# A change to a kernel

A Trainium2 kernel in raw Bass. Each change is traced through the code before it is run; then its result is given, and at the end why.

## The inputs

From the reference program:

~~~python
kernel_name = 'mk_seq_postln_d1_jaxref_r4_981e43'
~~~

The reference program's inputs, by name, type and shape:

~~~text
L0_attn_x: float32 [32, 512, 256]
L0_attn_W_attn: float32 [256, 512]
L0_attn_b_attn: float32 [512]
L0_attn_W_k2: float32 [256, 256]
L0_attn_b_k2: float32 [256]
L0_attn_W_proj: float32 [256, 256]
L0_attn_b_proj: float32 [256]
L0_ffn_router_indices: int32 [512, 2]
L0_ffn_routing_weights: float32 [512, 8]
L0_ffn_gate_up_proj: float32 [8, 256, 512]
L0_ffn_gate_up_proj_bias: float32 [8, 512]
L0_ffn_down_proj: float32 [8, 256, 256]
L0_ffn_down_proj_bias: float32 [8, 256]
~~~

## The kernel

This version passes the check below. Parts that the changes do not touch are left out, as marked.

~~~python
from contextlib import ExitStack
import numpy as np
import concourse.bass as bass
from concourse import mybir
F32 = mybir.dt.float32
F32R = mybir.dt.float32r
BF16 = mybir.dt.bfloat16
I32 = mybir.dt.int32
ALU = mybir.AluOpType
ACT = mybir.ActivationFunctionType
P = 128
HEADS, HEAD_DIM = 16, 16
GROUP = 4
GROUPS = HEADS // GROUP
UNITS = 2 * GROUPS
SLOTS = 10
LEAD = 5
HIGH, LOW = 0, 1
PARTS_Q = (HIGH, HIGH, LOW)
PARTS_K = (HIGH, LOW, HIGH)
TERMS = len(PARTS_Q)
SCORE_ROWS = TERMS * HEAD_DIM
MAX_PARTS = 2
SIDES, SIDE = 2, 64
MASKED = -1e30
LN_EPS = 1e-5
HUGE = 3e38
SWIGLU_ALPHA, LIMIT = 1.702, 7.0
KEY_BANKS = [[(h, 0, 0)] for h in range(4)] + [[(h, 3, 0), (h, 1, 128)] for h in range(4)] + [
    [(0, 2, 0), (2, 2, 256)], [(1, 2, 0), (3, 2, 256)]]
BANK_OF = {(h, kb): (n, col) for n, parts in enumerate(KEY_BANKS) for h, kb, col in parts}
MAX_BANKS = [[(h, 3, 0)] for h in (1, 0, 3, 2)] + [[(h, 2, 0), (h, 0, 384)] for h in (1, 0, 3, 2)] + [
    [(1, 1, 0), (3, 1, 256)], [(0, 1, 0), (2, 1, 256)]]
MAX_BEFORE = [sum(len(b) for b in MAX_BANKS[:n]) for n in range(SLOTS + 1)]
TRIANGLES = [(512, 2, 1), (512, 2, 1), (512, 2, 2), (512, 2, 2), (256, 4, 1)]
PIECES = {(7, 7): ("k", 0, 0), (0, 7): ("q", 0, 1), (1, 7): ("k", 1, 2), (2, 7): ("q", 1, 3),
          (4, 7): ("k2", 0, 4), (5, 7): ("k2", 1, 5)}
N_PIECES = len(PIECES)
RING, KEY_DEPTH, MAX_DEPTH, JUNK = 6, 3, 3, 2
RUNS = {0: (0, 1, 2), 3: (3, 4), 5: (5, 6, 7), 8: (8, 9)}
FFN_SLOTS = (3, 4, 5, 7, 8, 9)
USUAL = {"proj": ((3, 7), (6, 7)), "added": ((4, 2), (7, 0)), "stats": ((5, 2), (6, 2), (8, 2), (9, 2)),
         "var": ((10, 3),), "guess": ((10, 4),), "refine": ((10, 5),), "apply": ((11, 6), (11, 7), (12, 6), (13, 6)), "store": ((13, 9),)}
LAST = {"proj": ((3, 7), (4, 7)), "added": ((3, 9), (4, 9)), "stats": ((4, 1), (4, 3), (5, 1), (5, 2)),
        "var": ((5, 3),), "guess": ((5, 4),), "refine": ((5, 5),), "apply": ((5, 7), (5, 8), (5, 9), (6, 0)), "store": ((6, 1),)}
def piece_ending(place, slot, ahead, batches):
    if (place, slot) not in PIECES:
        return None
    kind, hf, turn = PIECES[place, slot]
    b = ahead + (2 if place == UNITS - 1 else 1)
    return (kind, hf, b, N_PIECES * b + turn) if 0 <= b < batches else None
def build_layer(nc, x, x_turned, w_attn, b_qk, w_k2, w_proj, b_proj,
                router_indices, routing_weights, w_up, b_up, w_down, b_down, out):
    batches, tokens, width = x.shape
    blocks = tokens // P
    halves = width // P
    pairs = HEADS // SIDES
    pairs_half = pairs // halves
    experts, _, inter2 = w_up.shape
    inter = inter2 // 2
# ... lines 61 to 66 left out
    with ctx:
        def sb(name, shape, dt=F32):
            return ctx.enter_context(nc.sbuf_tensor(name, shape, dt))
        def ps(name, cols):
            return ctx.enter_context(nc.psum_tensor(name, [P, cols], F32))
        def sem(name):
            return ctx.enter_context(nc.semaphore(name))
        ident = sb("ident", [P, P])
        wq = [sb(f"wq_{part}", [P, halves, 2 * halves, P], F32R) for part in "hl"]
        wk2 = [sb(f"wk2_{part}", [P, halves, halves, P], F32R) for part in "hl"]
        wp = [sb(f"wp_{part}", [P, halves, width], F32R) for part in "hl"]
        bias_qk = sb("bias_qk", [P, 3 * halves])
        bias2 = sb("bias2", [P, width])
        stacks_at = nc.sbuf_base
        stack_q = [sb(f"stack_q{i}", [P, pairs, tokens], F32R) for i in range(2)]
        stack_k = [sb(f"stack_k{i}", [P, pairs, tokens], F32R) for i in range(2)]
        stack_k2 = [sb(f"stack_k2{i}", [P, pairs, tokens], F32R) for i in range(2)]
        prob_at = nc.sbuf_base
        prob = [sb(f"prob{i}", [P, 1024]) for i in range(RING)]
        wq_full = nc.alloc_sbuf_tensor_at("wq_full", [P, halves, 2 * halves, P], F32, offset=prob_at)
        wk2_full = nc.alloc_sbuf_tensor_at("wk2_full", [P, halves, halves, P], F32, offset=prob_at + pairs * tokens)
        wp_full = nc.alloc_sbuf_tensor_at("wp_full", [P, halves, width], F32, offset=prob_at + 3 * pairs * tokens)
        row_ones = [nc.alloc_sbuf_tensor_at(f"row_ones{a}", [P, 3], F32, offset=prob_at + 2 * pairs * tokens + 32 * a) for a in range(2)]
        value1 = sb("value1", [P, blocks, HEADS, HEAD_DIM + 1])
        value2 = sb("value2", [P, blocks, HEADS, HEAD_DIM + 1])
# ... lines 92 to 94 left out
        y_second = [sb(f"y_second{i}", [P, blocks, GROUP, HEAD_DIM]) for i in range(2)]
        y_t = [sb(f"y_t_{part}", [P, halves, tokens], F32R) for part in "hl"]
        x_full_at = nc.sbuf_base
        x_full = sb("x_full", [P, halves, tokens])
        x_t = [sb(f"x_t_{part}", [P, halves, tokens], F32R) for part in "hl"]
        heads_t = sb("heads_t", [P, tokens])
        part_f = sb("part_f", [P, tokens])
        part_h = [sb(f"part_h{i}", [P, tokens], F32R) for i in range(2)]
        part_l = [sb(f"part_l{i}", [P, tokens], F32R) for i in range(2)]
        max_cols = [sb(f"max_cols{i}", [P, 2, SIDES, pairs, blocks]) for i in range(2)]
        neg_f = sb("neg_f", [64, P])
        neg_h = sb("neg_h", [64, P], F32R)
# ... lines 107 to 117 left out
        shift = sb("shift", [P, blocks])
        x1_routed = nc.alloc_sbuf_tensor_at("x1_routed", [P, blocks, width], F32, offset=x_full_at)
        score_t = [ps(f"score_t{i}", 512) for i in range(KEY_DEPTH)]
        score = [ps(f"score{i}", 512) for i in range(MAX_DEPTH)]
# ... lines 122 to 125 left out
        s_stack = {(kind, hf): sem(f"s_stack_{kind}{hf}") for kind in ("q", "k", "k2") for hf in range(halves)}
        s_maxrow = [sem(f"s_maxrow{i}") for i in range(2)]
        s_const, s_empty, s_ones, s_bias, s_wsplit, s_wpsplit = (
            sem(f"s_{n}") for n in ("const", "empty", "ones", "bias", "wsplit", "wpsplit"))
# ... lines 130 to 136 left out
        s_mask, s_split, s_xsplit, s_ysplit, s_value2, s_added, s_biased, s_ln = (
            sem(f"s_{n}") for n in ("mask", "split", "xsplit", "ysplit", "value2", "added", "biased", "ln"))
# ... lines 139 to 148 left out
        GATE, UP, DOWN = range(3)
        def over_stack(name, stack, first, shape, dt=F32):
            at = stacks_at + (2 * stack + spare) * pairs * tokens * 4 + 4 * first
            return nc.alloc_sbuf_tensor_at(name, [P, *shape], dt, offset=at)[:, :] if len(shape) == 1 else \
                nc.alloc_sbuf_tensor_at(name, [P, *shape], dt, offset=at)[:, :, :]
        Q, K, K2 = range(3)
        weight_cols = halves * (inter2 + width)
# ... lines 156 to 176 left out
        EXPERTS_FROM, PER_EXPERT = 10, 6
# ... lines 178 to 184 left out
        def up_of(time):
            i = step_at.get(time, 0) - EXPERTS_FROM
            ex, k = divmod(i, PER_EXPERT)
            if i < 0 or ex >= experts or k not in (0, 1, 2, 4):
                return None
            k = (0, 1, 2, None, 3)[k]
            return ex, k // 2, k % 2
        def down_of(time):
            i = step_at.get(time, 0) - EXPERTS_FROM
            ex, k = divmod(i, PER_EXPERT)
            return (ex - 1, (k - 3) // 2) if i >= PER_EXPERT and k in (3, 5) else None
        times = range(SLOTS * (-UNITS - 2), SLOTS * end + tail)
        NORMS = batches + 1
        TWICE_SCALE, TWICE_EPS = 1.0 + LN_EPS, LN_EPS * LN_EPS
        def due(what, time):
            for b in range(max(0, time // SLOTS // UNITS - 2), min(batches, time // SLOTS // UNITS)):
                for n, (u, slot) in enumerate((LAST if b == batches - 1 else USUAL)[what]):
                    if time == SLOTS * (UNITS * (b + 1) + u) + slot:
                        return b, n
            return None
        def unit_parts(unit):
            return unit // UNITS, unit % UNITS // GROUPS, unit % GROUPS
# ... lines 207 to 221 left out
        def guess_rstd(e, m):
            e.wait_ge(s_ln, 7 * m + 1)
            e.activation(log_var[:, :], var_eps[:, :], ACT.Ln).then_inc(s_rstd, 1)
            e.wait_ge(s_rstd, 2 * m + 1)
            e.activation(rstd[:, 0, :], log_var[:, :], ACT.Exp, scale=-0.5).then_inc(s_rstd, 1)
        def apply_norm(e, m, t, dst, src):
            if t == 0:
                e.wait_ge(s_ln, 7 * (m + 1))
            e.activation(dst[:, t, :], src[:, t, :], ACT.Identity, bias=shift[:, t:t + 1],
                         scale=rstd[:, 4, t:t + 1]).then_inc(s_apply, 1)
        def fill_stack(e, a, i):
            stack = (stack_k, stack_k2)[a][i]
            zeros = bass.AP(ident[:, :].tensor, ident[:, :].offset, [list(ident[:, :].ap[0]), [0, pairs], [0, tokens]])
            e.activation(stack[:, :, :], zeros, ACT.Identity, bias=row_ones[a][:, 2:3], scale=0.0).then_inc(s_filled[2 * a + i], 1)
        def stack_piece(e, kind, hf, b, n):
            stack = {"q": stack_q, "k": stack_k, "k2": stack_k2}[kind][b % 2]
            terms = PARTS_Q if kind == "q" else PARTS_K
            if b < 2 and kind != "q":
                e.wait_ge(s_filled[(2 if kind == "k2" else 0) + b], 1)
            if b >= 2:
                reader = UNITS * (b - 2) + (0 if kind == "k" else GROUPS) + (hf + 1) * GROUPS // halves - 1
                e.wait_ge(s_key, SLOTS * (reader + 1))
            for part, tile in enumerate((part_h[n % 2], part_l[n % 2])):
                e.wait_ge(s_split, 2 * n + part + 1)
                for term in range(TERMS):
                    if terms[term] == part:
                        for side in range(SIDES):
                            row = SIDE * side + term * HEAD_DIM
                            e.dma_start(stack[row:row + HEAD_DIM, hf * pairs_half:(hf + 1) * pairs_half, :].bitcast(F32),
                                        tile[SIDE * side:SIDE * (side + 1), :].bitcast(F32)).then_inc(s_stack[kind, hf], 16)
        def take_stats(e, m, t, src):
            if t == 0 and m:
                e.wait_ge(s_aggr, m)
            e.bn_stats(stats[:, t, :], src[:, t, :]).then_inc(s_stats, 1)
        def aggregate(e, m):
            e.wait_ge(s_stats, blocks * (m + 1))
            if m:
                e.wait_ge(s_ln, 7 * m)
            for t in range(blocks):
                done = e.bn_aggr(mean_var[:, t, :], stats[:, t, :])
            done.then_inc(s_aggr, 1)
        block = ctx.enter_context(nc.Block())
        @block.sync
        def _(e):
            e.dma_start(x_full[:, :, :], x_turned[0].rearrange("(h p) t -> p h t", p=P)).then_inc(s_xt, 16)
            e.dma_start(wq_full[:, :, :, :], w_attn.rearrange("(h p) (w n) -> p h w n", p=P, n=P)).then_inc(s_wq, 16)
            e.dma_start(bias_qk[:, :], b_qk).then_inc(s_wq, 16)
            e.dma_start(wk2_full[:, :, :, :], w_k2.rearrange("(h p) (w n) -> p h w n", p=P, n=P)).then_inc(s_wk2, 16)
            for time in times:
                unit, slot = divmod(time, SLOTS)
                place, ahead = unit % UNITS, unit // UNITS
                b = ahead + 1
                if (place, slot) == (7, 5) and 0 <= b < batches:
                    if b == 0:
                        e.wait_ge(s_const, 3)
                    else:
                        e.wait_ge(s_value2, GROUPS * b)
                    e.dma_start(x_next[:, 0:last, :], x[b, 1:1 + last * P, :].rearrange("(t p) c -> p t c", p=P)).then_inc(s_next, 16)
                    e.dma_start(x_next[0:P - 1, last, :], x[b, 1 + last * P:tokens, :]).then_inc(s_next, 16)
                b = ahead + 2
                if (place, slot) == (3 if b == 1 else 0, 8) and 1 <= b < batches:
                    e.wait_ge(s_xsplit, 2 * halves * b)
                    e.dma_start(x_full[:, :, :], x_turned[b].rearrange("(h p) t -> p h t", p=P)).then_inc(s_xt, 16)
                ended = time - 7
                piece = piece_ending(ended // SLOTS % UNITS, ended % SLOTS, ended // SLOTS // UNITS, batches)
                if piece and not (piece[0] == "q" and piece[2] == 0):
                    stack_piece(e, *piece)
                    if piece[3] == N_PIECES // 3:
                        e.dma_start(x_in[0][:, :, :], x[0].rearrange("(t p) c -> p t c", p=P)).then_inc(s_x, 16)
                        e.dma_start(wp_full[:, :, :], w_proj.rearrange("(h p) n -> p h n", p=P)).then_inc(s_wproj, 16)
                        e.dma_start(bias2[:, :], b_proj.rearrange("(o n) -> o n", o=1).to_broadcast([P, width])).then_inc(s_wproj, 16)
                if piece and piece[3] == N_PIECES:
                    e.dma_start(x_in[1][:, :, :], x[1].rearrange("(t p) c -> p t c", p=P)).then_inc(s_x, 16)
                b = ahead + 1
                if (place, slot) == (6, 3) and 2 <= b < batches:
                    if b >= 3:
                        e.wait_ge(s_out, 16 * (b - 2))
                    e.dma_start(x_in[b % 3][:, :, :], x[b].rearrange("(t p) c -> p t c", p=P)).then_inc(s_x, 16)
                for a, b in ((0, ahead + 1), (1, ahead)):
                    if (place, slot) == ((7, 3), (3, 3))[a] and 0 <= b < batches:
                        if b >= 2:
                            e.wait_ge(s_key, SLOTS * UNITS * (b - 1))
                        for part, tile in enumerate((neg_h, neg_l)):
                            e.wait_ge(s_negl, 2 * (2 * b + a) + part + 1)
                            for side in range(SIDES):
                                row = SIDE * side + SCORE_ROWS + MAX_PARTS * a + part
                                e.dma_start(stack_q[b % 2][row:row + 1, :, :].bitcast(F32),
                                            tile[32 * side:32 * (side + 1), :].bitcast(F32)).then_inc(s_maxrow[a], 16)
                now_due = due("store", time)
                if now_due:
                    b = now_due[0]
                    e.wait_ge(s_apply, blocks * (b + 1))
                    e.dma_start(out[b].rearrange("(t p) c -> p t c", p=P), x_in[b % 3][:, :, :]).then_inc(s_out, 16)
                if time == SLOTS * (last_batch + 1):
                    e.wait_ge(s_xsplit, 2 * halves * batches)
                    e.wait_ge(s_out, 16)
                    e.dma_start(x1_routed[:, :, :], out[0].rearrange("(t p) c -> p t c", p=P)).then_inc(s_x1, 16)
                if step_at.get(time) == LOADS:
                    e.wait_ge(s_key, SLOTS * last_batch)
                    e.dma_start(chosen_i, router_indices.rearrange("(t p) k -> p t k", p=P)).then_inc(s_fin, 16)
                    e.dma_start(route, routing_weights.rearrange("(t p) k -> p t k", p=P)).then_inc(s_fin, 16)
                    e.dma_start(down_b[0:experts, :], b_down).then_inc(s_fin, 16)
                    e.dma_start(up_b_rows[0:n_rows, :], b_up.rearrange("x (r p) -> (x r) p", p=P)).then_inc(s_fin, 16)
                    for ex in range(2):
                        e.dma_start(up_w[ex], w_up[ex].rearrange("(h p) n -> p h n", p=P)).then_inc(s_fup[ex], 16)
                        e.dma_start(down_w[ex], w_down[ex].rearrange("(h p) n -> p h n", p=P)).then_inc(s_fdown[ex], 16)
                if step_at.get(time - 1) == UP_BIAS:
                    e.wait_ge(s_fcopy, 4)
                    e.dma_start(up_b[64:128, :], up_b_odd[0:64, :]).then_inc(s_fbias, 16)
                made = up_of(time - 1)
                if made and made[1:] == (halves - 1, 1) and made[0] + 2 < experts:
                    ex = made[0]
                    e.wait_ge(s_fgu, 2 * halves * (ex + 1))
                    e.dma_start(up_w[ex % 2], w_up[ex + 2].rearrange("(h p) n -> p h n", p=P)).then_inc(s_fup[ex % 2], 16)
                made = down_of(time - 1)
                if made and made[1] == 1 and made[0] + 2 < experts:
                    ex = made[0]
                    e.wait_ge(s_fdn, 2 * (ex + 1))
                    e.dma_start(down_w[ex % 2], w_down[ex + 2].rearrange("(h p) n -> p h n", p=P)).then_inc(s_fdown[ex % 2], 16)
            for pair in range(2):
                rows2 = slice(2 * pair, 2 * pair + 2)
                e.wait_ge(s_apply, blocks * (NORMS - 1) + 2 * pair + 2)
                e.dma_start(out[0].rearrange("(t p) c -> p t c", p=P)[:, rows2, :], result[:, rows2, :]).then_inc(s_out, 16)
            e.wait_ge(s_out, 16 * (batches + 2))
        @block.gpsimd
        def _(e):
            e.memset(ident[:, :], 1.0).then_inc(s_const, 1)
            e.wait_ge(s_const, 1)
            e.affine_select(out=ident[:, :], in_=ident[:, :], compare_op=ALU.is_equal, fill=0.0,
                            base=0, pattern=[[1, P]], channel_multiplier=-1).then_inc(s_const, 1)
            e.memset(x_next[:, :, :], 0.0).then_inc(s_const, 1)
            e.memset(value1[:, :, :, :], 1.0).then_inc(s_const, 1)
            e.memset(value2[:, :, :, :], 1.0).then_inc(s_const, 1)
            for tile in (mask_rows[0], mask_rows[1], mask_first):
                e.memset(tile[:, :], 0.0).then_inc(s_const, 1)
            e.wait_ge(s_const, 8)
            for a in range(2):
                tri = mask_rows[a][:, tokens - P:tokens]
                e.affine_select(out=tri, in_=tri, compare_op=ALU.is_ge, fill=MASKED, base=-a, pattern=[[-1, P]],
                                channel_multiplier=1).then_inc(s_const, 1)
            e.affine_select(out=mask_first[:, :], in_=mask_first[:, :], compare_op=ALU.is_ge, fill=MASKED, base=-1,
                            pattern=[[-1, P]], channel_multiplier=1).then_inc(s_const, 1)
            for time in times:
                unit, slot = divmod(time, SLOTS)
                place, ahead = unit % UNITS, unit // UNITS
                if 0 <= unit < end and slot % 2:
                    pair = time // 2
                    step, runs, cut = TRIANGLES[slot // 2]
                    view = prob[pair % RING][:, :].rearrange("p (r s) -> p r s", s=step)[:, :, 0:cut * P]
                    e.wait_ge(s_exp, time + 1)
                    e.affine_select(out=view, in_=view, compare_op=ALU.is_ge, fill=0.0, base=-unit_parts(unit)[1],
                                    pattern=[[0, runs], [0, cut], [1, P]], channel_multiplier=-1).then_inc(s_mask, 1)
                for half in range(2):
                    if (place, slot) == ((4, 4), (7, 6))[half] and 0 <= ahead < batches:
                        rows2 = x_in[ahead % 3][:, 2 * half:2 * half + 2, :]
                        wide = bass.AP(bias2[:, :].tensor, bias2[:, :].offset, [list(bias2[:, :].ap[0]), [0, 2], [1, width]])
                        e.wait_ge(s_value1, ahead + 1)
                        if ahead == 0:
                            e.wait_ge(s_bias, 1)
                        e.tensor_tensor(rows2, rows2, wide, ALU.add).then_inc(s_biased, 1)
                for a, b in ((0, ahead + 1), (1, ahead)):
                    if (place, slot) == ((7, 2), (3, 2))[a] and 0 <= b < batches:
                        m = 2 * b + a
                        e.wait_ge(s_negh, m + 1)
                        if m:
                            e.wait_ge(s_maxrow[1 - a], 16 * MAX_PARTS * SIDES * (b + a))
                        e.tensor_copy(neg_h[:, :], neg_f[:, :]).then_inc(s_negl, 1)
                        e.wait_ge(s_negl, 2 * m + 1)
                        e.tensor_tensor(neg_l[:, :], neg_f[:, :], neg_h[:, :].bitcast(F32), ALU.subtract).then_inc(s_negl, 1)
                done = unit - 2
                if slot == 0 and 0 <= done < end:
                    b, a, g = unit_parts(done)
                    chans = slice(g * GROUP * HEAD_DIM, (g + 1) * GROUP * HEAD_DIM)
                    y = y_sum[:, :, chans].rearrange("p t (h d) -> p t h d", d=HEAD_DIM)
                    e.wait_ge(s_normal, done + 1)
                    if a:
                        if g == 0:
                            e.wait_ge(s_value2, GROUPS * (b + 1))
                        e.tensor_tensor(y, y, y_second[g % 2][:, :, :, :], ALU.add).then_inc(s_added, 1)
                    else:
                        nxt = x_next[:, :, chans].rearrange("p t (h d) -> p t h d", d=HEAD_DIM)
                        if g == 0:
                            e.wait_ge(s_next, 32 * (b + 1))
                        if b >= 1:
                            e.wait_ge(s_pv, GROUP * (UNITS * (b - 1) + GROUPS + g + 1))
                        e.tensor_tensor(value2[:, :, GROUP * g:GROUP * g + GROUP, 0:HEAD_DIM], nxt, y,
                                        ALU.subtract).then_inc(s_value2, 1)
                ended = time - 3
                piece = piece_ending(ended // SLOTS % UNITS, ended % SLOTS, ended // SLOTS // UNITS, batches)
                if piece:
                    n, i = piece[3], piece[3] % 2
                    e.wait_ge(s_full, n + 1)
                    if n >= 2:
                        was, was_hf = [v[:2] for v in PIECES.values() if v[2] == (n - 2) % N_PIECES][0]
                        e.wait_ge(s_stack[was, was_hf], 16 * TERMS * SIDES * ((n - 2) // N_PIECES + 1))
                    e.tensor_copy(part_h[i][:, :], part_f[:, :]).then_inc(s_split, 1)
                    e.wait_ge(s_split, 2 * n + 1)
                    e.tensor_tensor(part_l[i][:, :], part_f[:, :], part_h[i][:, :].bitcast(F32), ALU.subtract).then_inc(s_split, 1)
                for c in range(halves):
                    b = ahead + 2
                    if (place, slot) == (6, (4, 7)[c]) and 0 <= b < batches:
                        if c == 0:
                            e.wait_ge(s_xt, 16 * (b + 1))
                            if b:
                                e.wait_ge(s_piece, N_PIECES * b)
                        e.tensor_copy(x_t[HIGH][:, c, :], x_full[:, c, :]).then_inc(s_xsplit, 1)
                        e.wait_ge(s_xsplit, 2 * (halves * b + c) + 1)
                        e.tensor_tensor(x_t[LOW][:, c, :], x_full[:, c, :], x_t[HIGH][:, c, :].bitcast(F32),
                                        ALU.subtract).then_inc(s_xsplit, 1)
                for hf in range(halves):
                    if (place, slot) == ((0, 7), (1, 7))[hf] and 0 <= ahead - 1 < batches:
                        b = ahead - 1
                        e.wait_ge(s_yt, halves * b + hf + 1)
                        if b:
                            e.wait_ge(s_proj, 2 * b)
                        e.tensor_copy(y_t[HIGH][:, hf, :], heads_t[:, :]).then_inc(s_ysplit, 1)
                        e.wait_ge(s_ysplit, 2 * (halves * b + hf) + 1)
                        e.tensor_tensor(y_t[LOW][:, hf, :], heads_t[:, :], y_t[HIGH][:, hf, :].bitcast(F32), ALU.subtract).then_inc(s_ysplit, 1)
                if (place, slot) == (7, 9) and 0 <= ahead + 1 < batches:
                    b = ahead + 1
                    if b == 0:
                        e.wait_ge(s_wproj, 32)
                        e.tensor_tensor(bias2[:, :], bias2[:, :], bias2[:, :], ALU.add).then_inc(s_bias, 1)
                        e.tensor_copy(wp[HIGH][:, :, :], wp_full[:, :, :]).then_inc(s_wpsplit, 1)
                        e.wait_ge(s_wpsplit, 1)
                        e.tensor_tensor(wp[LOW][:, :, :], wp_full[:, :, :], wp[HIGH][:, :, :].bitcast(F32),
                                        ALU.subtract).then_inc(s_wpsplit, 1)
                    e.wait_ge(s_x, 16 * (b + 1))
                    if b:
                        e.wait_ge(s_pv, GROUP * (UNITS * (b - 1) + GROUPS))
                    e.tensor_copy(value1[:, :, :, 0:HEAD_DIM],
                                  x_in[b % 3][:, :, :].rearrange("p t (h d) -> p t h d", d=HEAD_DIM)).then_inc(s_value1, 1)
                now_due = due("var", time)
                if now_due:
                    b = now_due[0]
                    e.wait_ge(s_aggr, b + 1)
                    e.tensor_scalar(var_eps[:, :], mean_var[:, :, 1], TWICE_SCALE if b else 1.0, TWICE_EPS if b else LN_EPS,
                                    ALU.mult, ALU.add).then_inc(s_ln, 1)
                now_due = due("refine", time)
# ... lines 461 to 471 left out
        def _(e):
# ... lines 473 to 476 left out
            for time in times:
                unit, slot = divmod(time, SLOTS)
                place, ahead = unit % UNITS, unit // UNITS
                if 0 <= unit < end:
                    pair = time // 2
# ... lines 482 to 487 left out
                    e.activation(prob[pair % RING][:, slot % 2 * 512:slot % 2 * 512 + 512], score_t[time % KEY_DEPTH][:, :], ACT.Exp,
                                 scale=1.0 / np.sqrt(HEAD_DIM).item()).then_inc(s_exp, 1)
                piece = piece_ending(place, slot, ahead, batches)
                if piece:
                    kind, hf, b, n = piece
# ... lines 493 to 498 left out
                    e.activation(part_f[:, :], misc[:, :], ACT.Identity, bias=bias_qk[:, column:column + 1]).then_inc(s_full, 1)
                ended = time - 7
                piece = piece_ending(ended // SLOTS % UNITS, ended % SLOTS, ended // SLOTS // UNITS, batches)
                if piece and piece[0] == "q" and piece[2] == 0:
                    stack_piece(e, *piece)
                    fill_stack(e, piece[1], 1)
                if slot == 2 and 0 <= unit - 1 < end:
# ... lines 506 to 508 left out
                    if unit >= 2:
                        e.wait_ge(s_turned, unit - 1)
                    if place in (1, 2) and ahead >= 1:
                        e.wait_ge(s_ysplit, 2 * (halves * (ahead - 1) + place))
                    e.activation(heads_t[:, :], out_t[:, :], ACT.Identity, bias=sum_floor[:, 0:1]).then_inc(s_heads, 1)
                for a, b in ((0, ahead + 1), (1, ahead)):
                    if (place, slot) == ((7, 2), (3, 2))[a] and 0 <= b < batches:
                        m = 2 * b + a
                        e.wait_ge(s_neg_pe, m + 1)
# ... lines 518 to 520 left out
                for hf in range(halves):
                    if (place, slot) == ((0, 4), (1, 4))[hf] and 0 <= ahead - 1 < batches:
                        b = ahead - 1
                        e.wait_ge(s_yt_pe, halves * b + hf + 1)
# ... lines 525 to 548 left out
                    e.activation(up_b_odd[0:64, :].rearrange("p (w x f) -> p w x f", w=2, x=experts),
                                 turned[:, :, :, :, 1], ACT.Copy).then_inc(s_fcopy, 1)
                if i == COEF:
                    e.wait_ge(s_fturn, 4)
                    e.activation(coef_t[0:experts, :], banks[GATE][0:experts, :], ACT.Copy).then_inc(s_fcopy, 1)
                made = up_of(time - 1)
                if made and made[2] == 0:
                    n = halves * made[0] + made[1]
                    e.wait_ge(s_fgate, n + 1)
                    if n >= 2:
                        e.wait_ge(s_finner, n - 1)
                    e.activation(sigm[n % 2], gate[n % 2], ACT.Exp, scale=-SWIGLU_ALPHA).then_inc(s_fexp, 1)
                made = up_of(time - 2)
                if made and made[2] == 1:
                    n = halves * made[0] + made[1]
                    e.wait_ge(s_fsig, n + 1)
                    e.activation(sigm[n % 2], sigm[n % 2], ACT.Ln).then_inc(s_finv, 1)
                    e.wait_ge(s_finv, 2 * n + 1)
                    e.activation(sigm[n % 2], sigm[n % 2], ACT.Exp, scale=-1.0).then_inc(s_finv, 1)
            guess_rstd(e, NORMS - 1)
            for t in range(blocks):
                apply_norm(e, NORMS - 1, t, result, ffn)
        @block.tensor
        def _(e):
            e.wait_ge(s_const, 11)
            e.wait_ge(s_empty, 1)
            def weigh(unit, kb, first, count, start=False, stop=False):
                b, a, g = unit_parts(unit)
                value = value2 if a else value1
                for h in range(GROUP):
                    n, col = BANK_OF[h, kb]
                    pair = (SLOTS * unit + n) // 2
                    at = n % 2 * 512 + col + first - P * kb
                    if h == 0 or BANK_OF[h, kb][0] // 2 != BANK_OF[h - 1, kb][0] // 2:
                        e.wait_ge(s_mask, pair + 1)
                    done = e.matmul(out_t[32 * h:32 * h + HEAD_DIM + 1, first:first + count], value[:, kb, GROUP * g + h, :],
                                    prob[pair % RING][:, at:at + count], start=start, stop=stop, skip_group_check=True)
                done.then_inc(s_pv, 1)
            for time in times:
                unit, slot = divmod(time, SLOTS)
                place, ahead = unit % UNITS, unit // UNITS
                for at in RUNS.get(slot, ()):
                    now = SLOTS * unit + at
                    here, later = 0 <= unit < end, 0 <= unit + LEAD < end
                    if here:
                        b, a, g = unit_parts(unit)
                        if at == 0 and g == 0:
                            if b < 2:
                                e.wait_ge(s_filled[2 * a + b], 1)
                            e.wait_ge(s_maxrow[a], 16 * MAX_PARTS * SIDES * (b + 1))
                        if now >= KEY_DEPTH:
                            e.wait_ge(s_exp, now - KEY_DEPTH + 1)
                    if later:
                        b, a, g = unit_parts(unit + LEAD)
                        number = now + SLOTS * LEAD
                        if at == 0 and g % (GROUPS // halves) == 0:
                            hf = g * halves // GROUPS
                            e.wait_ge(s_stack["q", hf], 16 * TERMS * SIDES * (b + 1))
                            e.wait_ge(s_stack["k2" if a else "k", hf], 16 * TERMS * SIDES * (b + 1))
                        if number >= MAX_DEPTH:
                            u, n = divmod(number - MAX_DEPTH, SLOTS)
                            e.wait_ge(s_max, MAX_BEFORE[SLOTS] * u + MAX_BEFORE[n + 1])
                    for i in range(2):
                        if here and i < len(KEY_BANKS[at]):
                            b, a, g = unit_parts(unit)
                            h, kb, col = KEY_BANKS[at][i]
                            pair, side = divmod(GROUP * g + h, SIDES)
                            rows = slice(SIDE * side, SIDE * side + SCORE_ROWS + MAX_PARTS * (a + 1))
                            keys = (stack_k2 if a else stack_k)[b % 2]
                            n = tokens - P * kb
                            done = e.matmul(score_t[now % KEY_DEPTH][:, col:col + n], keys[rows, pair, kb * P:(kb + 1) * P],
                                            stack_q[b % 2][rows, pair, kb * P:tokens], start=True, stop=True)
                            if i == len(KEY_BANKS[at]) - 1:
                                done.then_inc(s_key, 1)
                        if later and i < len(MAX_BANKS[at]):
                            b, a, g = unit_parts(unit + LEAD)
                            h, qb, col = MAX_BANKS[at][i]
                            pair, side = divmod(GROUP * g + h, SIDES)
                            rows = slice(SIDE * side, SIDE * side + SCORE_ROWS)
                            keys = (stack_k2 if a else stack_k)[b % 2]
                            n = P * (qb + 1)
                            done = e.matmul(score[number % MAX_DEPTH][:, col:col + n], stack_q[b % 2][rows, pair, qb * P:(qb + 1) * P],
                                            keys[rows, pair, 0:n], start=True, stop=True)
                            if i == len(MAX_BANKS[at]) - 1:
                                done.then_inc(s_qry, 1)
                if slot == 2 and 0 <= unit - 1 < end:
                    weigh(unit - 1, 1, P, 3 * P)
                    weigh(unit - 1, 3, 3 * P, P)
                    weigh(unit - 1, 2, 2 * P, 2 * P, stop=True)
                b = ahead - 1
                if 0 <= b < batches:
                    for hf in range(halves):
                        if (place, slot) == ((0, 4), (1, 4))[hf]:
                            e.wait_ge(s_full, min(N_PIECES * (b + 2) + 1 + hf, N_PIECES * batches))
                            e.wait_ge(s_added, GROUPS * b + GROUPS // halves * (hf + 1))
                            if hf:
                                e.wait_ge(s_yt, halves * b + 1)
                            for t in range(blocks):
                                done = e.transpose(misc[:, t * P:(t + 1) * P], y_sum[:, t, hf * P:(hf + 1) * P], ident[:, :])
                            done.then_inc(s_yt_pe, 1)
                if slot == 4 and 0 <= unit - 1 < end:
# ... lines 650 to 652 left out
                    done.then_inc(s_turned, 1)
                piece = piece_ending(place, slot, ahead, batches)
                if piece:
                    kind, hf, b, n = piece
# ... lines 657 to 660 left out
                    if n:
                        e.wait_ge(s_full, n)
                    if place == 0 and ahead >= 1:
                        e.wait_ge(s_yt, halves * ahead - 1)
                    if place == 1 and ahead >= 1:
                        e.wait_ge(s_yt, halves * ahead)
                    if place == 4 and ahead >= 1:
                        e.wait_ge(s_attended, 2 * ahead - 1)
                    if place == 7 and ahead + 1 >= 0:
                        e.wait_ge(s_negh, 2 * ahead + 3)
                    for c in range(halves):
                        if n % N_PIECES == 0:
                            e.wait_ge(s_xsplit, 2 * (halves * b + c + 1))
                        for i, (pw, px) in enumerate(zip(PARTS_K, PARTS_Q)):
                            w = wk2[pw][:, c, hf, :] if kind == "k2" else wq[pw][:, c, hf + (0 if kind == "q" else halves), :]
                            done = e.matmul(misc[:, :], w, x_t[px][:, c, :], start=(c == 0 and i == 0),
                                            stop=(c == halves - 1 and i == TERMS - 1))
                    done.then_inc(s_piece, 1)
                for a, b in ((0, ahead + 1), (1, ahead)):
                    if (place, slot) == ((7, 2), (3, 2))[a] and 0 <= b < batches:
                        e.wait_ge(s_max, MAX_BEFORE[SLOTS] * (UNITS * b + GROUPS * (a + 1)))
                        e.wait_ge(s_full, min(N_PIECES * (b + 1) + (4 if a else 0), N_PIECES * batches))
                        if ahead >= 1:
                            if a:
                                e.wait_ge(s_yt, halves * ahead)
                            else:
                                e.wait_ge(s_attended, 2 * ahead)
                        e.transpose(misc[0:64, 0:P], max_cols[b % 2][:, a, :, :, :].rearrange("p s h q -> p (s h q)"),
                                    ident[:, :]).then_inc(s_neg_pe, 1)
                now_due = due("proj", time)
                if now_due:
                    b, pair = now_due
                    e.wait_ge(s_ysplit, 2 * halves * (b + 1))
                    e.wait_ge(s_full, min(N_PIECES * (b + 2) + (6 if pair else 4), N_PIECES * batches))
                    if pair:
                        e.wait_ge(s_attended, 2 * b + 1)
# ... lines 697 to 745 left out
                if made:
# ... lines 747 to 750 left out
                    if n == 0:
                        if two:
                            e.wait_ge(s_fadd, 1)
                    else:
                        e.wait_ge(s_flift if two else s_fgate, 2 * n if two else n)
                    for c in range(halves):
                        done = e.matmul(banks[two], up_w[ex % 2][:, c, 2 * P * fb + two:2 * P * (fb + 1):2], x1_t[:, c, :],
# ... lines 758 to 776 left out
        def _(e):
            e.wait_ge(s_const, 2)
            for a in range(2):
                first = SCORE_ROWS + MAX_PARTS * a
                e.tensor_tensor(row_ones[a][:, 0:2], ident[:, first:first + 2], ident[:, SIDE + first:SIDE + first + 2],
                                ALU.add).then_inc(s_ones, 1)
                e.wait_ge(s_ones, 2 * a + 1)
                e.tensor_tensor(row_ones[a][:, 2:3], row_ones[a][:, 0:1], row_ones[a][:, 1:2], ALU.add).then_inc(s_ones, 1)
            e.memset(out_t[:, :], 0.0).then_inc(s_empty, 1)
            for i, (parts, full) in enumerate(((wq, wq_full), (wk2, wk2_full))):
                if i == 0:
                    e.wait_ge(s_wq, 32)
                else:
                    e.wait_ge(s_wk2, 16)
                    e.wait_ge(s_piece, 1)
# ... lines 792 to 802 left out
            for time in times:
                unit, slot = divmod(time, SLOTS)
                place, ahead = unit % UNITS, unit // UNITS
                if 0 <= unit + LEAD < end:
                    b, a, g = unit_parts(unit + LEAD)
                    number = time + SLOTS * LEAD
                    for i, (h, qb, col) in enumerate(MAX_BANKS[slot]):
                        head, n = GROUP * g + h, P * (qb + 1)
                        mask = mask_first[:, :] if a and qb == 0 else mask_rows[a][:, tokens - n:tokens]
                        count = MAX_BEFORE[SLOTS] * (unit + LEAD) + MAX_BEFORE[slot] + i
                        if i == 0:
# ... lines 814 to 816 left out
                        e.tensor_tensor_reduce(junk[count % JUNK][:, 0:n], score[number % MAX_DEPTH][:, col:col + n], mask, 1.0, -3e38,
                                               ALU.add, ALU.max, max_cols[b % 2][:, a, head % SIDES, head // SIDES, qb:qb + 1]).then_inc(s_max, 1)
                if slot == 4 and 0 <= unit - 1 < end:
                    b, a, g = unit_parts(unit - 1)
# ... lines 821 to 823 left out
                    y = y_sum[:, :, chans].rearrange("p t (h d) -> p t h d", d=HEAD_DIM)
                    wide = bass.AP(rden[:, :, :].tensor, rden[:, :, :].offset,
                                   [list(rden[:, :, :].ap[0]), [GROUP, blocks], [1, GROUP], [0, HEAD_DIM]])
                    e.wait_ge(s_turned, unit)
                    if unit - 1:
# ... lines 829 to 833 left out
                    elif not a and b:
                        e.wait_ge(s_yt_pe, halves * (b - 1) + g // (GROUPS // halves) + 1)
                    e.tensor_tensor(y_second[g % 2][:, :, :, :] if a else y, heads[:, :, :, 0:HEAD_DIM], wide, ALU.mult).then_inc(s_normal, 1)
                now_due = due("added", time)
                if now_due:
# ... lines 839 to 868 left out
                if made:
# ... lines 870 to 877 left out
                    if two == 0:
                        e.tensor_scalar(gate[n % 2], banks[GATE], bias, LIMIT, ALU.add, ALU.min).then_inc(s_fgate, 1)
                    else:
                        e.tensor_scalar(lift[n % 2], banks[UP], bias, LIMIT, ALU.add, ALU.min).then_inc(s_flift, 1)
                        e.wait_ge(s_flift, 2 * n + 1)
                        e.tensor_scalar(lift[n % 2], lift[n % 2], -LIMIT, 1.0, ALU.max, ALU.add).then_inc(s_flift, 1)
                made = down_of(time)
                if made:
                    ex, pair = made
                    e.wait_ge(s_fdn, 2 * ex + pair + 1)
                    if ex == 0:
                        e.wait_ge(s_fadd, pair + 1)
                    else:
                        e.wait_ge(s_facc, 2 * (2 * (ex - 1) + pair + 1))
                    for j in range(2):
# ... lines 893 to 913 left out
NAMES = ["L0_attn_x", "x_turned", "L0_attn_W_attn", "b_qk", "L0_attn_W_k2", "L0_attn_W_proj",
         "L0_attn_b_proj", "L0_ffn_router_indices", "L0_ffn_routing_weights", "L0_ffn_gate_up_proj",
         "L0_ffn_gate_up_proj_bias", "L0_ffn_down_proj", "L0_ffn_down_proj_bias"]
def by_side(a):
    lead, n = a.shape[:-1], a.shape[-1] // (HEADS * HEAD_DIM)
    a = a.reshape(*lead, n, 2, HEADS // 4, SIDES, HEAD_DIM)
    return np.moveaxis(a, -3, -1).reshape(*lead, -1)
def kernel(**inputs):
# ... lines 922 to 927 left out
    laid["L0_attn_W_k2"] = by_side(np.asarray(inputs["L0_attn_W_k2"]))
    rows = [by_side(np.asarray(inputs[n])).reshape(-1, P) for n in ("L0_attn_b_attn", "L0_attn_b_k2")]
    laid["b_qk"] = np.concatenate(rows).T
    arrays, args = {}, []
    for name in NAMES:
        a = np.ascontiguousarray(laid[name])
        arrays[name] = a
        args.append(nc.dram_tensor(name, a.shape, mybir.dt.from_np(a.dtype), kind="ExternalInput").ap())
    shape = arrays["L0_attn_x"].shape
    args.append(nc.dram_tensor("layer_out", shape, F32, kind="ExternalOutput").ap())
# ... lines 938 to 941 left out
~~~

## The check

Each version is built for the chip and then run in the instruction-level simulator with its race detector on. The run must end, and the outputs must be finite and agree with the reference within bounds. A version can fail by a data race, a semaphore race, a deadlock, NaN or inf, wrong values, a read of memory that it has not written, or a refusal by the build. The simulator fills memory that was never written with NaN and refuses most reads of bytes that still belong to an earlier tile. The race detector takes semaphore waits and drains, with what follows from them, as order. Queue order serves between TensorE's matmuls and transposes, except in the row-tile case below; on another engine it does not order a compute instruction's write after an earlier compute instruction's read, whatever the distance. It also counts as data races, when nothing orders them, two engines on one PSUM bank and 32-partition quadrant, reads included; two matmuls from different row tiles of one tiling mode into one bank and quadrant; and two Pool instructions in which different Q7 cores both read or both write the same 16 partitions, the cores being counted from each operand's start partition. A wait on an engine's compute instruction covers its earlier compute instructions. Most reads of SBUF or PSUM bytes last written under another tensor's name are refused, padding included.

## Change 1, to the kernel above

~~~diff
--- before.py
+++ after.py
@@ -303,10 +303,9 @@
                             e.wait_ge(s_key, SLOTS * UNITS * (b - 1))
                         for part, tile in enumerate((neg_h, neg_l)):
                             e.wait_ge(s_negl, 2 * (2 * b + a) + part + 1)
-                            for side in range(SIDES):
-                                row = SIDE * side + SCORE_ROWS + MAX_PARTS * a + part
-                                e.dma_start(stack_q[b % 2][row:row + 1, :, :].bitcast(F32),
-                                            tile[32 * side:32 * (side + 1), :].bitcast(F32)).then_inc(s_maxrow[a], 16)
+                            one = stack_q[b % 2][SCORE_ROWS + MAX_PARTS * a + part:, 0, :].bitcast(F32)
+                            rows = bass.AP(one.tensor, one.offset, [[SIDE * one.ap[0][0], SIDES], [1, pairs * tokens]])
+                            e.dma_start(rows, tile[:, :].bitcast(F32)).then_inc(s_maxrow[a], 16)
                 now_due = due("store", time)
                 if now_due:
                     b = now_due[0]
@@ -384,7 +383,7 @@
                         m = 2 * b + a
                         e.wait_ge(s_negh, m + 1)
                         if m:
-                            e.wait_ge(s_maxrow[1 - a], 16 * MAX_PARTS * SIDES * (b + a))
+                            e.wait_ge(s_maxrow[1 - a], 16 * MAX_PARTS * (b + a))
                         e.tensor_copy(neg_h[:, :], neg_f[:, :]).then_inc(s_negl, 1)
                         e.wait_ge(s_negl, 2 * m + 1)
                         e.tensor_tensor(neg_l[:, :], neg_f[:, :], neg_h[:, :].bitcast(F32), ALU.subtract).then_inc(s_negl, 1)
@@ -406,7 +405,7 @@
                             e.wait_ge(s_pv, GROUP * (UNITS * (b - 1) + GROUPS + g + 1))
                         e.tensor_tensor(value2[:, :, GROUP * g:GROUP * g + GROUP, 0:HEAD_DIM], nxt, y,
                                         ALU.subtract).then_inc(s_value2, 1)
-                ended = time - 3
+                ended = time - (6 if place == 3 else 3)
                 piece = piece_ending(ended // SLOTS % UNITS, ended % SLOTS, ended // SLOTS // UNITS, batches)
                 if piece:
                     n, i = piece[3], piece[3] % 2
@@ -595,7 +594,7 @@
                         if at == 0 and g == 0:
                             if b < 2:
                                 e.wait_ge(s_filled[2 * a + b], 1)
-                            e.wait_ge(s_maxrow[a], 16 * MAX_PARTS * SIDES * (b + 1))
+                            e.wait_ge(s_maxrow[a], 16 * MAX_PARTS * (b + 1))
                         if now >= KEY_DEPTH:
                             e.wait_ge(s_exp, now - KEY_DEPTH + 1)
                     if later:
~~~

### Trace

**Step 1. Hunks in order.**
- Sync, neg rows: the loop over `side` and its two `dma_start` calls become one `dma_start` per part into a hand-built `bass.AP` over `stack_q[b % 2]`. `s_maxrow[a]` now gets 16 per part.
- Pool, neg split: the wait on `s_maxrow[1 - a]` loses the factor `SIDES`.
- Pool, piece split: `ended` is `time - 6` when `place == 3`, else `time - 3`. Touches `part_f`, `part_h`, `part_l`, `s_split`, `s_full`, `s_stack`.
- TensorE: the wait on `s_maxrow[a]` loses `SIDES`.

**Step 2. Shape and bytes of the new destination.** `pairs` is 16 // 2 = 8. `max_cols` is transposed into 64 rows, so 2 · 8 · blocks = 64, blocks is 4 and `tokens` is 512. A row of `stack_q` is 8 · 512 = 4096 elements, so `one.ap[0][0]` should be 4096. The AP is `[[64 * 4096, 2], [1, 4096]]`, starting at partition 48 + 2a + part. For a=0, part 0 that names partitions 48 and 112; for a=1, part 1, 51 and 115. All lie under 128, and the run of 4096 ends exactly at the row's end. The later dim stays inside its partition. The Trainium skill (DMA page) says the DGE takes the partition from dim 0 only and applies later steps inside the row; here only dim 0 moves partitions, so nothing is mis-addressed. The rule of a step of exactly one row is stated for compute-engine operands, and this is a DMA.

**Step 3. Does the data order survive?** The source is `tile[:, :]`, 64 × 128 = 8192 elements, and the destination holds 2 × 4096 = 8192. Source partition 31 ends at element 4095, the last of partition 48; source partition 32 begins at 4096, the first of partition 112. Formerly side 1 took `tile[32:64]` into row 64 + 48 + ..., the same mapping. Unequal shapes alone do not refuse it: `stack_piece` already moves `[64, 512]` into `[16, 4, 512]`.

**Step 4. Is the dtype still F32?** `stack_q` is F32R, and a float32r destination casts, which HWDGE cannot do. `one` ends with `.bitcast(F32)`, and the new AP takes `one.tensor`. An AP is a tensor handle, an offset and step/count pairs; the dtype sits in the handle. So a bitcast result must carry an F32 handle, and `bass.AP(one.tensor, ...)` inherits it. Both widths are 4 bytes, so offset and step need no rescaling. No cast arises from the printed form; the builder's own code is not shown.

**Step 5. Counts on `s_maxrow`.** Per batch and per `a`, two parts give 2 · 16 = 32. TensorE at unit 8b (a=0) or 8b+4 (a=1) waits for 16 · 2 · (b+1): 32 for b=0, 64 for b=1. Pool at m waits on the other semaphore. With m=1 (b=0, a=1) it wants `s_maxrow[0]` ≥ 32, the total after b=0. With m=2 (b=1, a=0) it wants `s_maxrow[1]` ≥ 32, after b=0. A middle m=5 (b=2, a=1) wants `s_maxrow[0]` ≥ 96, three batches. Every printed wait is changed; no printed waiter keeps 64 per batch.

**Step 6. Can a later DMA fill an earlier wait?** Each wait is for a full batch of increments. The next increments on `s_maxrow[0]`, for b+1, need `s_negl` of m=2b+2. Pool reaches that after m=2b+1, which waited for `s_maxrow[0]` = 32(b+1). Two batches never overlap on one semaphore, and the two parts in flight are both needed by the full count. The HWDGE share may use few engines (2 and 64 outer sizes give k=2), but the wait is for the full 16 of each DMA, which covers the data.

**Step 7. Overlap with other accesses of `stack_q`.** Is the a=1 write at place 3 crossing TensorE's reads in units 0 to 3? Those read `SIDE*side` up to 48 + 2, that is rows 0–49 and 64–113. The writes go to 50, 51, 114 and 115. They are disjoint by partition if the detector follows the step of 64; a bounding range would falsely include 64–113. The exact bytes are disjoint. Against the older batch, `s_key` ≥ 80(b−1) still precedes the DMA for b ≥ 2. Piece DMAs write term rows 0–47 and 64–111, also disjoint. `neg_h` and `neg_l` are rewritten only after the Pool wait of step 5.

**Step 8. Which pieces move?** The keys of `PIECES` sit at slot 7 of places 7, 0, 1, 2, 4, 5. With `time - 3` they are split at slot 0 of places 0, 1, 2, 3, 5, 6. At place 3, `time - 6` runs over (2,4) … (2,9), (3,0) … (3,3), so (2,7) is met once, at (3,3). At (3,0) it gives (2,4), no piece. No piece is skipped or doubled; turn 3, the q half 1, is merely three slots later. `s_split` keeps its order of n.

**Step 9. Does the delay create a cycle?** Pool now does the neg split at (3,2) before the turn-3 split. That waits for `s_negh`, which follows the TensorE transpose at (3,2). That one waits for `s_full` ≥ 6(b+1)+4, so for ScalarE's evacuation of turn 3 at (2,7); a left-out wait there likely concerns the preceding content of `part_f`, split at (2,0). It also waits for `s_max` through unit 8b+7, which VectorE does at unit 8b+2. None of the printed waits needs the turn-3 split. Sync's neg DMA is at (3,3), its piece DMA at (3,4), after Pool's (3,3).

**Step 10. Other users of the delayed split.** At (3,3) Pool first waits for `s_exp` of that time; the exponent comes from matmuls of run (3,4), held by earlier exponents and by `s_max`, not by turn 3. TensorE needs `s_stack["q", 1]` when g=2 of the next batch comes, at place 5. For b=0, ScalarE issues the piece DMA itself at (3,4); at that time Pool has no neg step (b would be −1), so `s_split` arrives. The next `part_f` write is at (4,7). The buffer wait, n−2 = turn 1, was served by sync at (1,4). No cycle closes.

**Step 11. Neighbours on Pool.** The cast and subtract keep their own `s_split` wait between them, start at partition 0 and span all 128 partitions, so each core keeps its own 16. Left out: ScalarE's neg and piece waits (493–498, 518–520).

**Step 12. Weighing.** Counts, mapping and order all close. The riskiest new access is the DMA to partitions 50/114 beside TensorE's reads of 64–113; `[[SIDE * one.ap[0][0], SIDES], [1, pairs * tokens]]` keeps it off them, with `s_key` covering the older batch. The residual risk is the builder's or detector's handling of a 64-row step in dim 0. The forecast is a pass.

Verdict before the run: it passes the check (chance of passing: 80 in 100).

### Result

The version passed the check. It also gave the right result on a Trainium2 chip.

## Why change 1 passed

A near version failed with a data race:

~~~text
RaceCondition: Single-core race (core 0)
WRITE(part_h1) without proper synchronization with prior op READ(part_h1) which is Pool instruction #28, but this WRITE is only synchronized with Pool instructions through #27.
Prior Instruction I-2483 :  PL TensorTensor wait:S[s_split]>=7 out=[dt.float32r@part_l1_set:[[512, 128], [1, 512]]] in=[dt.float32@part_f_set:[[512, 128], [1, 512]], dt.float32@part_h1_set:[[512, 128], [1, 512]]] op=AluOpType.subtract  update:S[s_split]++1
Current Instruction I-2486 :  PL TensorCopy wait:S[s_stack_q0]>=96 out=[dt.float32r@part_h1_set:[[512, 128], [1, 512]]] in=[dt.float32@part_f_set:[[512, 128], [1, 512]]]  update:S[s_split]++1
~~~

From that version to this one:

~~~diff
--- before.py
+++ after.py
@@ -406,5 +406,5 @@
                         e.tensor_tensor(value2[:, :, GROUP * g:GROUP * g + GROUP, 0:HEAD_DIM], nxt, y,
                                         ALU.subtract).then_inc(s_value2, 1)
-                ended = time - (6 if place == 3 and slot >= 3 else 3)
+                ended = time - (6 if place == 3 else 3)
                 piece = piece_ending(ended // SLOTS % UNITS, ended % SLOTS, ended // SLOTS // UNITS, batches)
                 if piece:
~~~

The change could most easily break in `ended = time - (6 if place == 3 else 3)`: moving one split three slots later must neither skip nor repeat a piece. At place 3 slot 0 it gives (2,4), which is no piece. At slot 3 it gives (2,7), met once.

The near version kept `time - 3` for slots 0 to 2. So (2,7) was met at (3,0) and again at (3,3), and piece n=3 was split twice. The message fits: I-2483 waits `s_split` >= 7, which is 2·3+1, so it is the first split's subtract, reading `part_h1`. I-2486 waits `s_stack_q0` >= 96 = 16·3·2, the wait for n−2=1, and rewrites `part_h1`.

That wait concerns the piece before last in the buffer, so it cannot cover a read by the same piece's own split. The check's rule decides it: Pool queue order does not order a write after an earlier read. With one split per piece, the next writer of `part_h1` waits for the earlier piece's `s_stack`. The full count includes the DMAs of the LOW part, which came after `e.wait_ge(s_split, 2 * n + part + 1)` with `part` 1, hence after the subtract. A chip run of the near version: not run.

The trace in hindsight. Step 8 decided it: it ran place 3 slot by slot and found (2,7) once, "No piece is skipped or doubled". That is exactly the near version's fault.

Step 10 is false for batch 0: "was served by sync at (1,4)". Turn 1 is a "q" piece, and sync's guard `not (piece[0] == "q" and piece[2] == 0)` leaves it to ScalarE, still at (1,4). The order holds either way.

Step 9 rested partly on ScalarE's left-out waits. Steps 4 and 7 left open how the builder takes the F32 handle and how the detector takes the step of 64 rows; the pass settles both for this checker, and the correct chip run shows the DMA placed its rows properly there.

To carry over. When an offset into a schedule becomes conditional on the place or slot, list the times each event is met across the switch point and check it fires exactly once; a repeated Pool write is not protected by a wait meant for the buffer's previous user.
